# A change to a kernel

A Trainium2 kernel in raw Bass. Each change is traced through the code before it is run; then its result is given, and at the end why.

## The inputs

From the reference program:

~~~python
kernel_name = 'mk_flamingo_gated_d1_seqx_r4_6d0349'
~~~

The reference program's inputs, by name, type and shape:

~~~text
x: float32 [4, 512, 256]
ctx_1024: float32 [4, 1024, 256]
g_xattn: float32 [1]
g_ffn: float32 [1]
L0_xattn_Wq: float32 [256, 256]
L0_xattn_bq: float32 [256]
L0_xattn_Wk: float32 [256, 256]
L0_xattn_bk: float32 [256]
L0_xattn_Wv: float32 [256, 256]
L0_xattn_bv: float32 [256]
L0_xattn_Wo: float32 [256, 256]
L0_xattn_bo: float32 [256]
L0_ffn_gate_w: float32 [256, 8]
L0_ffn_gate_b: float32 [8]
L0_ffn_sw1: float32 [1, 256, 512]
L0_ffn_sb1: float32 [1, 512]
L0_ffn_sw2: float32 [1, 256, 256]
L0_ffn_sb2: float32 [1, 256]
L0_ffn_rw1: float32 [8, 256, 512]
L0_ffn_rb1: float32 [8, 512]
L0_ffn_rw2: float32 [8, 256, 256]
L0_ffn_rb2: float32 [8, 256]
~~~

## The kernel

This version passes the check below. Parts that the changes do not touch are left out, as marked.

~~~python
import math
from contextlib import ExitStack
import concourse.bass as bass
from concourse import mybir
F32 = mybir.dt.float32
F32R = mybir.dt.float32r
BF16 = mybir.dt.bfloat16
I32 = mybir.dt.int32
U32 = mybir.dt.uint32
ALU = mybir.AluOpType
ACT = mybir.ActivationFunctionType
X_AXIS = mybir.AxisListType.X
P = 128
NB, NQ, NK, D = 4, 512, 1024, 256
NH, DH = 16, 16
DT = D // P
QT = NQ // P
# ... lines 18 to 25 left out
NE = 9
NR = NE - 1
FF = 256
EARLY = 2
LATE = NE - EARLY
# ... lines 31 to 33 left out
REGION = NQ * NB + P
SPARES = NR - 1
SLOTS = NR * REGION + SPARES * P
TILES_R = NB * NQ * 2 // P + NR - 1
TAB = 40
ZG = 11
# ... lines 40 to 43 left out
BLK = 512
EPS = 1e-5
SCALE = 1.0 / DH ** 0.5
def build(nc, x, ctx_in, gates, wqkv, bqkv, wo, bo, gate_w, gate_b, wexp, b1, b2, ident, tri, out):
    dram = lambda name, shape, dt: nc.dram_tensor(name, shape, dt, kind="Internal").ap()
    q_parts = dram("q_parts", [NB, 3, D, NQ], BF16)
# ... lines 50 to 53 left out
    acc = dram("acc", [NB * NQ + (1 + SPARES) * P, D], F32)
    w_parts = dram("w_parts", [LATE, P, 2 * WCOLS], F32)
    b1_parts = dram("b1_parts", [3, NE * 4 * P], BF16)
    b2_parts = dram("b2_parts", [3, NE * D], BF16)
    with ExitStack() as es:
        sb = lambda name, shape, dt=F32, st=es: st.enter_context(nc.sbuf_tensor(name, shape, dt))
        ps = lambda name, shape, st=es: st.enter_context(nc.psum_tensor(name, shape, F32))
        sem = lambda name: es.enter_context(nc.semaphore(name))
# ... lines 62 to 66 left out
        zg = sb("zg", [P, ZG, ROW])
        sb("rest", [P, 2 * WCOLS - ZG * ROW])
        W0 = nc.sbuf_base
        sP = ExitStack()
        b2_r = sb("b2_r", [NE, D], F32, sP)
        b1_t = sb("b1_t", [NE * 4, P], F32, sP)
        b2_p = sb("b2_p", [NE, 3, D], BF16, sP)
        b1_p = sb("b1_p", [NE * 4, 3, P], BF16, sP)
        sP.close()
        sb("early_weights", [P, EARLY, WU, UNIT], F32R)
        strip = nc.alloc_sbuf_tensor_at("strip", [MROWS - SROWS, HG, NQ], BF16, offset=W0 + 8192)
# ... lines 78 to 88 left out
        b1_s = sb("b1_s", [P, NE, 4])
# ... lines 90 to 103 left out
        z_names = [("a_in", [P, QT, D], F32), ("zT0", [P, 2, DT, BLK], F32R), ("wo_s", [P, DT, D], F32),
                   ("aT", [P, DT, BLK], F32), ("zT1", [P, 2, DT, BLK], F32R), ("zT2", [P, 2, DT, BLK], F32R),
# ... lines 106 to 109 left out
                   ("slot_f", [P, 2 * QT], F32), ("slot_u", [P, NB, 2 * QT], U32), ("nt2", [P, 2, QT], F32),
                   ("tok", [P, NB * QT], U32), ("spare", [P, 1 + SPARES], U32)]
# ... lines 112 to 114 left out
        brow1 = sb("brow1", [P, NE, 2 * D], BF16, sZ)
        brow2 = sb("brow2", [P, NE, D], BF16, sZ)
        sZ.close()
        a_in, zT0, wo_s, aT, zT1, zT2, zx012, pt, small, cmp, rank, chosen, before, held, uone, slf, slot_f, slot_u, nt2, tok, spare = (
            sb(*a) for a in z_names)
        def lT(b):
            return a_in[0:NR, 0:2].rearrange("e t d -> e (t d)") if b < 3 else cmp[0:NR].rearrange("e a r n -> e (a r n)")
# ... lines 122 to 125 left out
        b_names = [("pr", [P, 4, HG, NQ], F32), ("vt", [P, NG, KT, HG * VW], F32), ("osb", [P, NQ], F32),
                   ("rden", [P, QT * HG], F32), ("ast", [P, 2, QT, HG * DH], F32)]
        pr, vt, osb, rden, ast = (sb(*b, sB) for b in b_names)
        a_last = vt[:, 0].rearrange("p k c -> p (k c)").rearrange("p (t d) -> p t d", d=D)
        over = sum(nbytes(a, t) for _, a, t in a_names) - sum(nbytes(a, t) for _, a, t in z_names + b_names)
# ... lines 131 to 147 left out
        fill = zg[:, ZG - 1]
        spare_ids = zg[:, ZG - 2, 0:SPARES * 8].rearrange("p (k c) -> p k c", c=8)
# ... lines 150 to 154 left out
        ids = sb("ids", [P, TAB], U32)
        LU = -(-(nc.sbuf_base - W0) // (4 * UNIT))
        wall = nc.alloc_sbuf_tensor_at("wall", [P, LU + LATE * WU, UNIT], F32R, offset=W0)
        kq_at = W0 + (LU + (LATE - NG) * WU) * 4 * UNIT
        assert kq_at >= B_END
        kq = nc.alloc_sbuf_tensor_at("kq", [MROWS, NG, HG * (NK + NQ)], BF16, offset=kq_at)
# ... lines 161 to 169 left out
        psS = ps("psS", [P, 2, NQ], pb)
        psO = ps("psO", [P, 2, NQ], pb)
        pb.close()
        psX = ps("psX", [P, 2, BLK])
        psH = ps("psH", [P, 2, 2, BLK])
        psY = ps("psY", [P, 2, BLK])
        psE = psO[:].rearrange("p a t -> p (a t)")
        psL = psO[:, 0]
        psZ, psR, psG, psQ = psX, psH[:, 0], psH[:, 1], psY
# ... lines 179 to 204 left out
        a_ld = sem("a_in"); at_full = sem("at_full"); at_ok = sem("at_ok")
        tail_c = sem("tail_in"); bo_in = sem("bo_in"); b_in = sem("bias_in"); bt_full = sem("bias_turned"); bt_ok = sem("bias_turn_copied"); bp_ok = sem("bias_parts"); bp_c = sem("bias_chain"); io_c = sem("index_chain"); bp_st = sem("bias_stored")
        xb_ok = sem("x_biased"); u_ok = sem("prefix_ok")
        wo_full = sem("wo_full"); wo_taken = sem("wo_taken"); zn_ok = sem("zn_ok"); zt_full = sem("zt_full")
        zt_hi = sem("zt_hi"); zt_ok = sem("zt_ok"); rch = sem("router_chain")
        lg_full = sem("lg_full"); lg_sb = sem("lg_sb"); lt_full = sem("lt_full")
# ... lines 211 to 217 stand in the diff
        wp_hi = sem("staged_hi"); wp_ok = sem("staged_lo"); wp_st = sem("staged_stored"); wl_ld = sem("late_weights_in")
        zg_ld = [sem(f"tile_in{s}") for s in range(ZG)]
        zz_full = sem("tile_turned"); zz_hi = sem("tile_hi"); zz_ok = sem("tile_ok")
        rh_full = sem("tile_h"); rs_ok = sem("tile_silu"); rg_ok = sem("tile_gated")
        rt_full = sem("tile_g_turned"); rt_hi = sem("tile_g_hi"); rt_ok = sem("tile_g_ok")
        id_ok = sem("tile_ids"); ry_full = sem("tile_y"); ry_ok = sem("tile_y_ok"); added = sem("tile_added"); issued = sem("tile_add_issued"); out_st = sem("out_stored")
        def w_at(e):
            return LU + WU * e if e < LATE else WU * (e - LATE)
        def raw_of(e):
            return (e + 1) % NE
# ... lines 228 to 233 left out
        def psB(b):
            return psX if b in (1, 2) else psY
# ... lines 236 to 263 left out
        def score_bank(s, j):
            if isinstance(s, int) and s >= TAIL and j >= 2:
                return psM[:, 1, (j - 2) * NQ:(j - 1) * NQ]
# ... lines 267 to 279 left out
        def _(sp):
# ... lines 281 to 296 left out
            def stores(b, load_next, beside=None):
# ... lines 298 to 302 left out
                for c in range(3):
# ... lines 304 to 311 left out
                    for m in range(DT):
                        sp.wait_ge(k_ok, 2 + 6 * b + 2 * c + m + 1)
                        dst = q_parts[b] if c == 2 else k_parts[b, :, :, c * BLK:(c + 1) * BLK]
                        sp.dma_start(dst[:, m * P:(m + 1) * P, :].rearrange("s p t -> p s t"),
# ... lines 316 to 389 left out
            sp.dma_start(a_in[:], attn[0]).then_inc(a_ld, 16)
            def load_output(b):
                sp.wait_ge(at_full, b)
                sp.dma_start(a_in[:], attn[b]).then_inc(a_ld, 16)
            sp.wait_ge(wp_st, 32 * LATE)
            for u in range(NG):
# ... lines 396 to 398 left out
                if u:
                    sp.wait_ge(s_full, HG * KT * (UNITS - NG + u))
                    late_weights(LATE - NG + u - 1, u - 1)
# ... lines 402 to 404 left out
            late_weights(LATE - 1, NG - 1)
            sp.wait_ge(pv_done, 4 + KT * UNITS)
            sp.wait_ge(bp_st, 16 * 6)
            sp.wait_ge(b2_ok, 1)
            sp.dma_start(b2_sh[0:3], b2_parts[:, NR * D:NE * D]).then_inc(b2_in, 16)
# ... lines 410 to 412 left out
            for e in range(1, LATE - NG):
                late_weights(e, NG + e)
            sp.wait_ge(fill_ok, 2)
            spare_rows = zs[NR * REGION:SLOTS].rearrange("(k p) c -> p k c", p=P)
            sp.dma_start(spare_rows[:, :, 0:264], fill[:, 0:264].unsqueeze(1).to_broadcast([P, SPARES, 264])).then_inc(fill_st, 16)
            sp.dma_start(spare_rows[:, :, 264:272], spare_ids).then_inc(fill_st, 16)
            def store_base(b):
                sp.wait_ge(y_taken, b + 1)
                sp.dma_start(acc[b * NQ:(b + 1) * NQ].rearrange("(t p) d -> p t d", p=P),
                             xs[:, b * QT:(b + 1) * QT]).then_inc(base_st, 16)
            sp.wait_ge(tab_ok, 1)
            for e in range(0, NR, 4):
# ... lines 425 to 431 stand in the diff
            sp.dma_start(brow2[0:3], b2_parts.rearrange("s (e c) -> s e c", e=NE)).then_inc(brow_ld, 16)
            store_base(1)
            sp.wait_ge(sc_last, 16 * 2 * QT)
            sp.wait_ge(fill_st, 16 * (2 + NR))
            sp.wait_ge(tab_ok, 2)
            sp.wait_ge(added, 16)
            def load_tile(i):
                if i >= ZG:
                    sp.wait_ge(ry_ok, i - ZG + 1)
                    sp.wait_ge(id_ok, i - ZG + 1)
                row, = table(mybir.EngineType.SP, T_ROW + i, 1, SLOTS - P)
                sp.dma_start(zg[:, i % ZG], zs[bass.ds(row, P)]).then_inc(zg_ld[i % ZG], 16)
            for i in range(4):
                load_tile(i)
            store_base(2)
            store_base(3)
            for i in range(4, TILES_R):
                load_tile(i)
            sp.wait_ge(added, 16 * (TILES_R + 1))
            for b in range(NB):
                sp.dma_start(out[b].rearrange("(p r) d -> p (r d)", p=P),
                             acc[b * NQ:(b + 1) * NQ].rearrange("(p r) d -> p (r d)", p=P)).then_inc(out_st, 16)
            sp.wait_ge(out_st, 16 * NB)
        @block.gpsimd
        def _(pool):
# ... lines 457 to 472 left out
            def split_max(n, parity):
                pool.wait_ge(mt_copied, n + 1)
                nc.gpsimd.tensor_tensor(msb[:, parity, 0], mcp[:], none[:].to_broadcast([HG * QT, P]), ALU.subtract).then_inc(m_chain, 1)
# ... lines 476 to 478 left out
                nc.gpsimd.tensor_tensor(msb[:, parity, 1], mcp[:], none[:].to_broadcast([HG * QT, P]), ALU.subtract).then_inc(m_chain, 1)
# ... lines 480 to 489 left out
            nc.gpsimd.dma_start(wraw[:, 0], wexp[raw_of(NE - 1)]).then_inc(raw_ld[0], 16)
            nc.gpsimd.dma_start(wraw[:, 1], wexp[raw_of(NE - 2)]).then_inc(raw_ld[1], 16)
# ... lines 492 to 511 left out
            nc.gpsimd.iota(tok[:], pattern=[[P, NB * QT]], base=0, channel_multiplier=1).then_inc(io_c, 1)
            nc.gpsimd.iota(spare[:], pattern=[[P, 1 + SPARES]], base=NB * NQ, channel_multiplier=1).then_inc(io_c, 1)
            nc.gpsimd.iota(i_raw[:, 0:NR], pattern=[[REGION // P, NR]], base=0, channel_multiplier=0).then_inc(io_c, 1)
            nc.gpsimd.iota(i_raw[:, NR:NR + P], pattern=[[1, P]], base=0, channel_multiplier=-1).then_inc(io_c, 1)
# ... lines 516 to 521 left out
            nc.gpsimd.tensor_tensor(bo_s, bo_s, tg[:, 0:1].to_broadcast([P, D]), ALU.mult).then_inc(u_ok, 1)
            pool.wait_ge(u_ok, 4)
            def bias_x(b):
                rows = xs[:, b * QT:(b + 1) * QT]
                nc.gpsimd.tensor_tensor(rows, rows, bo_s.unsqueeze(1).to_broadcast([P, QT, D]),
# ... lines 527 to 534 left out
            def stage(e):
                pool.wait_ge(raw_ld[0], 16 * (2 + e))
                nc.gpsimd.tensor_copy(wraw[:, 1].bitcast(F32R), wraw[:, 0]).then_inc(wp_hi, 1)
                pool.wait_ge(wp_hi, e + 1)
                nc.gpsimd.tensor_tensor(wraw[:, 0].bitcast(F32R), wraw[:, 0], wraw[:, 1], ALU.subtract).then_inc(wp_ok, 1)
                pool.wait_ge(wp_ok, e + 1)
                nc.gpsimd.dma_start(w_parts[e, :, 0:WCOLS], wraw[:, 1]).then_inc(wp_st, 16)
                nc.gpsimd.dma_start(w_parts[e, :, WCOLS:2 * WCOLS], wraw[:, 0]).then_inc(wp_st, 16)
# ... lines 543 to 548 stand in the diff
                if 3 <= n < 2 + LATE:
                    raw_in(n - 2)
                split_max(n + 1, (n + 1) % 2)
                if n < EARLY:
                    pool.wait_ge(raw_ld[n], 16)
                    prepare(n, NE - 1 - n, n)
                    if n == 1:
# ... lines 556 to 561 stand in the diff
                for k in range(2):
                    for t in range(QT):
                        nc.gpsimd.indirect_dma_start(
                            out=zs[:, :],
                            out_offset=bass.IndirectOffsetOnAxis(ap=slot_u[:, b, k * QT + t:k * QT + t + 1], axis=0),
                            in_=zx(b)[:, t], in_offset=None, bounds_check=SLOTS - 1).then_inc(sc_done if b < NB - 1 else sc_last, 16)
            pool.wait_ge(pv_done, 4 + KT * UNITS)
# ... lines 569 to 582 stand in the diff
            nc.gpsimd.iota(row_i[:, 64:64 + LAST_DRAIN + DRAIN], pattern=[[DRAIN, LAST_DRAIN // DRAIN + 1], [0, DRAIN]], base=0, channel_multiplier=0).then_inc(io_c, 1)
            nc.gpsimd.iota(row_i[:, 64 + LAST_DRAIN + DRAIN:], pattern=[[0, TAB + 2 - LAST_DRAIN - DRAIN]], base=LAST_DRAIN, channel_multiplier=0).then_inc(io_c, 1)
            pool.wait_ge(io_c, 9)
# ... lines 586 to 595 stand in the diff
                if i % 4 == 0:
                    waits = add_waits(mybir.EngineType.Pool, T_WAIT + i, 4)
                pool.wait_ge(ry_ok, i + 1)
                pool.wait_ge(id_ok, i + 1)
                if i % DRAIN == 0 and i <= LAST_DRAIN:
                    pool.wait_ge(added, 16 * (i + 1))
                else:
                    pool.wait_ge(added, waits[i % 4])
                nc.gpsimd.indirect_dma_start(
                    out=acc[:, :], out_offset=bass.IndirectOffsetOnAxis(ap=ids[:, i:i + 1], axis=0),
                    in_=ysb[:, i % YB], in_offset=None, bounds_check=NB * NQ + (1 + SPARES) * P - 1, compute_op=ALU.add,
                    engine_sem=issued).then_inc(added, 16)
        @block.scalar
        def _(act):
# ... lines 610 to 625 left out
            def biased(b, c):
                for m in range(DT):
                    act.wait_ge(f_full, 6 + 6 * b + 2 * c + m + 1)
                    act.wait_ge(qk_st[c], 32 * (b + 1))
                    nc.scalar.activation(parts[:, c, m, 0], psF[:, m], ACT.Identity,
# ... lines 631 to 691 left out
                        if k == KT - 1 and j == 1:
                            act.wait_ge(pv_done, 4 + KT * (n + 1))
                            nc.scalar.copy(osb[:], psO[:, u % 2]).then_inc(o_copied, 1)
                    for f, b_r in beside_attention.get(router_stage(u, k, last), ()):
                        f(b_r)
# ... lines 697 to 703 stand in the diff
                for k in range(DT):
                    nc.scalar.copy(zT(b)[:, 0, k], psX[:, k]).then_inc(zt_hi, 1)
            def r_logits(b):
                act.wait_ge(lg_full, b + 1)
                act.wait_ge(at_full, max(b + 1, 3))
                if b == 3:
                    act.wait_ge(cw_ok, b)
                nc.scalar.activation(lT(b), (psL if b < 3 else psX[:, 0])[0:NR], ACT.Identity, bias=gb_s[:, 0:1]).then_inc(lg_sb, 1)
            def r_exp(b):
                act.wait_ge(d_ok, b + 1)
# ... lines 714 to 720 stand in the diff
            for u in range(NG):
                unit_exps(NB - 1, u, True)
            def silu(b, j):
                act.wait_ge(h_full, 2 * b + j + 1)
                if b:
                    act.wait_ge(gl_ok, 2 * b - 1 + j)
                nc.scalar.activation(g[:, j], psH[:, j, 0], ACT.Silu, bias=b1_s[:, 0, j:j + 1]).then_inc(sil_ok, 1)
            def gated_high(b, j):
                if b > 1:
                    act.wait_ge(w2_done, b - 1)
                elif b:
# ... lines 732 to 752 stand in the diff
            silu(3, 0)
            silu(3, 1)
            gated_high(3, 0)
            gated_high(3, 1)
# ... lines 757 to 770 left out
            def tile_out(i):
                e, = table(mybir.EngineType.Activation, T_E + i, 1, NE - 1)
# ... lines 773 to 775 left out
                nc.scalar.activation(ysb[:, i % YB], psQ[:, i % 2, 0:D], ACT.Identity,
                                     scale=zg[:, i % ZG, bass.ds(e + D, 1)]).then_inc(ry_ok, 1)
# ... lines 778 to 790 left out
        def _(dve):
# ... lines 792 to 796 left out
            def variances(rows, base):
# ... lines 798 to 800 left out
                chain(last, base + 1)
# ... lines 802 to 804 left out
                chain(last, base + 2)
                V.tensor_scalar(veps[:], mv[:, :, 1], EPS, None, ALU.add).then_inc(var_ok, 1)
            def normalise(rows, dst, done, nth, base):
                dve.wait_ge(std_ok, nth)
                chain(V.reciprocal(rstd[:], std[:]), base + 1)
                chain(V.tensor_tensor(nt[:], rstd[:], rstd[:], ALU.mult), base + 2)
                chain(V.tensor_tensor(nt[:], nt[:], veps[:], ALU.mult), base + 3)
                chain(V.tensor_scalar(nt[:], nt[:], -0.5, 1.5, ALU.mult, ALU.add), base + 4)
                chain(V.tensor_tensor(rstd[:], rstd[:], nt[:], ALU.mult), base + 5)
                for t in range(QT):
                    last = V.tensor_scalar(dst[:, t], rows(t), mv[:, t, 0:1], rstd[:, t:t + 1],
# ... lines 816 to 856 left out
            A_LINKS = 2 + 5
            def phase_a(b, last):
                base = b * A_LINKS + 7
# ... lines 860 to 862 left out
                if not last:
                    dve.wait_ge(x_in, 16 * (NB - 1))
                    variances(x_rows(b + 1), base)
                    residues(b, 1)
                    low(b + 1, 0)
                    normalise(x_rows(b + 1), zA, z_ok, b + 2, base + 2)
# ... lines 869 to 876 left out
            V.tensor_copy(b1_t[:], psO[0:NE * 4, 0, 0:P]).then_inc(bt_ok, 1)
# ... lines 878 to 892 left out
            def unit(b, u, last):
# ... lines 894 to 905 left out
                if last:
                    V.tensor_tensor(a_last[:, :, u * HG * DH:(u + 1) * HG * DH].rearrange("p t (h d) -> p t h d", d=DH),
                                    psO[:, u % 2].rearrange("p (t h v) -> p t h v", h=HG, v=VW)[:, :, :, 0:DH],
                                    rden[:].rearrange("p (t h) -> p t h", h=HG).unsqueeze(3).to_broadcast([P, QT, HG, DH]),
# ... lines 910 to 912 left out
                V.tensor_tensor(ast[:, u % 2].rearrange("p t (h d) -> p (t h) d", d=DH), o[:, :, 0:DH],
                                rden[:].unsqueeze(2).to_broadcast([P, QT * HG, DH]), ALU.mult).then_inc(o_taken, 1)
# ... lines 915 to 919 left out
            def r_sum(b):
                rows = xs[:, b * QT:(b + 1) * QT]
                dve.wait_ge(wo_full, b + 1)
                dve.wait_ge(xb_ok, b + 1)
                V.scalar_tensor_tensor(out=rows, in0=(psX if b < 3 else psY)[:].rearrange("p a (t d) -> p (a t) d", d=D), scalar=tg[:, 0:1],
                                       in1=rows, op0=ALU.mult, op1=ALU.add).then_inc(wo_taken, 1)
                dve.wait_ge(wo_taken, b + 1)
                for t in range(QT):
                    last = V.bn_stats(stats[:, t], xs[:, b * QT + t])
                link(last)
                for t in range(QT):
                    last = V.bn_aggr(mv[:, t], stats[:, t])
                link(last)
            def r_scale(b):
                link(V.tensor_scalar(veps[:], mv[:, :, 1], EPS, None, ALU.add))
                link(V.tensor_scalar(nt[:].bitcast(I32), veps[:].bitcast(I32), 1, None, ALU.logical_shift_right))
                link(V.tensor_scalar(rstd[:].bitcast(I32), nt[:].bitcast(I32), -1.0, 1597463007.0, ALU.mult, ALU.add))
                for _ in range(3):
                    link(V.scalar_tensor_tensor(out=nt2[:, 0], in0=rstd[:], scalar=-0.5, in1=rstd[:], op0=ALU.mult, op1=ALU.mult))
                    link(V.tensor_tensor(nt2[:, 1], nt2[:, 0], veps[:], ALU.mult))
                    link(V.scalar_tensor_tensor(out=rstd[:], in0=nt2[:, 1], scalar=1.5, in1=rstd[:], op0=ALU.add, op1=ALU.mult))
                for t in range(QT):
                    last = V.tensor_scalar(zx(b)[:, t, 0:D], xs[:, b * QT + t], mv[:, t, 0:1], rstd[:, t:t + 1],
                                           ALU.subtract, ALU.mult)
                last.then_inc(zn_ok, 1)
            def r_low(b):
                for k in range(DT):
                    dve.wait_ge(zt_hi, 2 * b + k + 1)
                    V.tensor_tensor(zT(b)[:, 1, k], psX[:, k], zT(b)[:, 0, k].bitcast(F32), ALU.subtract).then_inc(zt_ok, 1)
            def r_shift(b):
                dve.wait_ge(lt_full, b + 1)
                lg = (psL if b < 3 else psX[:, 1])[:, 0:QT * NR].rearrange("p (t e) -> p t e", e=NR)
                link(V.tensor_reduce(small[:, 0], lg, X_AXIS, ALU.max, negate=True))
                V.tensor_tensor(pt[:, 0], lg, small[:, 0].unsqueeze(2).to_broadcast([P, QT, NR]),
                                ALU.add).then_inc(d_ok, 1)
            def r_choose(b):
                dve.wait_ge(ex_ok, b + 1)
                dve.wait_ge(xb_ok, NB)
                link(V.tensor_reduce(small[:, 1], pt[:, 1], X_AXIS, ALU.add))
                link(V.reciprocal(small[:, 2], small[:, 1]))
                link(V.tensor_tensor(pt[:, 2], pt[:, 1], small[:, 2].unsqueeze(2).to_broadcast([P, QT, NR]), ALU.mult))
                other = pt[:, 2].unsqueeze(2).to_broadcast([P, QT, NR, NR])
                own = pt[:, 2].unsqueeze(3).to_broadcast([P, QT, NR, NR])
                more, tie = (cmp[:, i].rearrange("p (t r) n -> p t r n", r=NR) for i in range(2))
                V.tensor_tensor(more, other, own, ALU.is_gt)
                link(V.tensor_tensor(tie, other, own, ALU.is_equal))
                link(V.tensor_tensor(tie, tie, trimask[:].unsqueeze(1).to_broadcast([P, QT, NR, NR]), ALU.mult))
                link(V.tensor_tensor(cmp[:, 0], cmp[:, 0], cmp[:, 1], ALU.add))
                link(V.tensor_reduce(rank[:], cmp[:, 0], X_AXIS, ALU.add))
                link(V.tensor_scalar(chosen[:], rank[:], 1.5, None, ALU.is_lt))
                link(V.scalar_tensor_tensor(out=pt[:, 3].rearrange("p t e -> p (t e)"), in0=rank[:], scalar=1.5,
                                            in1=pt[:, 2].rearrange("p t e -> p (t e)"), op0=ALU.is_lt, op1=ALU.mult))
                V.tensor_scalar(zx(b)[:, :, D:D + NR], pt[:, 3], tg[:, 1:2], None, ALU.mult)
                V.tensor_copy(zx(b)[:, :, D + NR:ROW].bitcast(U32),
                              tok[:, b * QT:(b + 1) * QT].unsqueeze(2).to_broadcast([P, QT, NR])).then_inc(cw_ok, 1)
                if b < NB - 1:
                    link(V.tensor_reduce(held[:], chosen[:].rearrange("p (t e) -> p e t", e=NR), X_AXIS, ALU.add))
                    link(V.tensor_tensor(before[:, b + 1], before[:, b], held[:], ALU.add))
            def r_slots(b):
                dve.wait_ge(px_full, b + 1)
                dve.wait_ge(cw_ok, b + 1)
                flat = psX[:, 1, 0:QT * NR]
                V.scalar_tensor_tensor(out=oh[:, 0].rearrange("p t e -> p (t e)"), in0=rank[:], scalar=0.5, in1=flat,
                                       op0=ALU.is_lt, op1=ALU.mult)
                link(V.scalar_tensor_tensor(out=oh[:, 1].rearrange("p t e -> p (t e)"), in0=rank[:], scalar=1.0, in1=flat,
                                            op0=ALU.is_equal, op1=ALU.mult))
                link(V.tensor_reduce(slot_f[:], oh.rearrange("p k t e -> p (k t) e"), X_AXIS, ALU.add))
                V.tensor_copy(slot_u[:, b], slot_f[:]).then_inc(sl_ok, 1)
            def r_counts():
                count = psX[0:1, 1, QT * NR:(QT + 1) * NR]
# ... lines 990 to 992 left out
            def r_table():
                thr, order, drained = rowc[:, 0:16], rowc[:, 16:16 + TAB], rowc[:, 64:64 + TAB]
                room = cmp[0:1].rearrange("o a r n -> o (a r n)")
                need = room[:, 0:NR * 16].rearrange("o (e j) -> o e j", j=16)
                n_t, ends, n_e = tf[:, 0, 0:NR], tf[:, 0, NR:2 * NR], tf[:, 0, 2 * NR:3 * NR]
                e_f, gone, at = tf[:, 1], tf[:, 2], tf[:, 3]
                link(V.tensor_tensor(need, n_e.unsqueeze(2).to_broadcast([1, NR, 16]),
                                     thr.unsqueeze(1).to_broadcast([1, NR, 16]), ALU.is_gt))
                link(V.tensor_reduce(n_t, need, X_AXIS, ALU.add))
                tri_u = room[:, 0:NR * NR].rearrange("o (r n) -> o r n", n=NR)
                link(V.tensor_tensor(tri_u, n_t.unsqueeze(1).to_broadcast([1, NR, NR]), trimask[0:1], ALU.mult))
                link(V.tensor_reduce(ends, tri_u, X_AXIS, ALU.add))
                link(V.tensor_tensor(ends, ends, n_t, ALU.add))
            def r_table_rest():
# ... lines 1007 to 1011 left out
                link(V.tensor_tensor(over, ends.unsqueeze(1).to_broadcast([1, TAB, NR]),
                                     order.unsqueeze(2).to_broadcast([1, TAB, NR]), ALU.is_le))
                link(V.tensor_reduce(e_f, over, X_AXIS, ALU.add))
                link(V.tensor_tensor(over, over, ends.unsqueeze(1).to_broadcast([1, TAB, NR]), ALU.mult))
# ... lines 1016 to 1021 left out
                link(V.tensor_scalar(at, e_f, LATE - 0.5, -float(LU + LATE * WU), ALU.is_gt, ALU.mult))
                link(V.tensor_scalar(at, at, float(LU), None, ALU.add))
                V.scalar_tensor_tensor(out=tab[:, T_W:T_W + TAB], in0=e_f, scalar=float(WU), in1=at,
                                       op0=ALU.mult, op1=ALU.add).then_inc(tab_ok, 1)
                link(V.scalar_tensor_tensor(out=gone, in0=e_f, scalar=NR - 0.5, in1=gone, op0=ALU.is_lt, op1=ALU.mult))
                link(V.tensor_tensor(gone, gone, drained, ALU.max))
# ... lines 1028 to 1034 stand in the diff
            dve.wait_ge(tail_c, 16)
            dve.wait_ge(tanh_ok, 1)
            dve.wait_ge(u_ok, 4)
            for u in range(NG):
                unit(NB - 1, u, True)
            def gate(b, j):
                dve.wait_ge(sil_ok, 2 * b + j + 1)
                V.scalar_tensor_tensor(out=g[:, j], in0=psH[:, j, 1], scalar=b1_s[:, 0, 2 + j:3 + j],
                                       in1=g[:, j], op0=ALU.add, op1=ALU.mult).then_inc(g_ok, 1)
            def gated_low(b, j):
                dve.wait_ge(gh_ok, 2 * b + j + 1)
                hi, lo = g_parts(b)
                V.tensor_tensor(lo[:, j], g[:, j], hi[:, j].bitcast(F32), ALU.subtract).then_inc(gl_ok, 1)
            def base(b):
                dve.wait_ge(w2_done, b + 1)
# ... lines 1050 to 1081 stand in the diff
            base(2)
            base(3)
            def tile_low(i):
                dve.wait_ge(zz_hi, i + 1)
                V.tensor_tensor(zgT[:, i % 2, 1], psZ[:, i % 2, 0:D].rearrange("p (k t) -> p k t", k=DT),
                                zgT[:, i % 2, 0].bitcast(F32), ALU.subtract).then_inc(zz_ok, 1)
                V.tensor_copy(ids[:, i:i + 1], zg[:, i % ZG, 264:265].bitcast(U32)).then_inc(id_ok, 1)
# ... lines 1089 to 1105 left out
        def _(pe):
# ... lines 1107 to 1114 left out
            def turn_max(n, parity, tiles, first=False):
                pe.wait_ge(m_free, 2 + tiles)
                if not first:
# ... lines 1118 to 1132 left out
            def project(b, c):
# ... lines 1134 to 1149 left out
                for m in range(DT):
# ... lines 1151 to 1157 left out
                    if m == 0 and c == 2 and isinstance(b, int) and b == NB - 1:
                        turn_max(0, 0, TILES, first=True)
# ... lines 1160 to 1168 left out
            tr(psO[0:NE * 4, 0, 0:P], b1_s[:].rearrange("p e m -> p (e m)"), idn[:]).then_inc(bt_full, 1)
# ... lines 1170 to 1179 left out
            def score_tile(s, slot, kt, j):
                if isinstance(s, int) and s >= TAIL:
                    if s == TAIL and j >= 2:
                        pe.wait_ge(m_free, 2 + UNITS * TILES)
                    elif s == TAIL:
# ... lines 1185 to 1247 left out
                    fin = tr(psO[:, u % 2, t * P:(t + 1) * P], osb[:, t * P:(t + 1) * P], idn[:])
                fin.then_inc(ot_full, 1)
            def r_attn(b):
                if b < NB - 1:
# ... lines 1252 to 1268 stand in the diff
                                  start=(k == 0), stop=(k == DT - 1))
                last.then_inc(wo_full, 1)
            def r_turn(b):
                pe.wait_ge(zn_ok, b + 1)
                pe.wait_ge(wo_taken, max(b + 1, 3))
                pe.wait_ge(zt_ok, 2 * b)
                for k in range(DT):
                    for t in range(QT):
                        last = tr(psX[:, k, t * P:(t + 1) * P], zx(b)[:, t, k * P:(k + 1) * P], idn[:])
                last.then_inc(zt_full, 1)
            def r_logits(b):
                pe.wait_ge(zt_ok, 2 * b + 2)
                if b == 0:
                    pe.wait_ge(o_taken, UNITS)
                elif b < 3:
                    pe.wait_ge(d_ok, b)
                for i, (wt, part) in enumerate(((gwH, 0), (gwL, 0), (gwH, 1))):
                    for k in range(DT):
                        last = mm((psL if b < 3 else psX[:, 0])[0:NR], wt[:, k], zT(b)[:, part, k], start=(i == 0 and k == 0),
                                  stop=(i == 2 and k == DT - 1))
                last.then_inc(lg_full, 1)
            def r_lturn(b):
                pe.wait_ge(lg_sb, b + 1)
                for t in range(QT):
                    last = mm((psL if b < 3 else psX[:, 1])[:, t * NR:(t + 1) * NR], lT(b)[:, t * P:(t + 1) * P], idn[0:NR, 0:NR],
                              start=True, stop=True)
                last.then_inc(lt_full, 1)
            def r_prefix(b):
                pe.wait_ge(cw_ok, b + 1)
                if b < 3:
                    pe.wait_ge(zt_ok, 6)
                    pe.wait_ge(sl_ok, b)
                else:
                    pe.wait_ge(d_ok, NB)
                at = psX[:, 1, 0:QT * NR].rearrange("p (t e) -> p t e", e=NR)
                of = chosen[:].rearrange("p (t e) -> p t e", e=NR)
                mm(at, uone[:, 0], of, start=True, stop=False)
                for t in range(QT - 1):
                    mm(at[:, t + 1:], uone[:, 1], of[:, t:t + 1].to_broadcast([P, QT - 1 - t, NR]), start=False, stop=False)
                last = mm(at, uone[:, 1], before[:, b:b + 1].to_broadcast([P, QT, NR]), start=False, stop=True)
                if b == NB - 1:
                    total = psX[:, 1, QT * NR:(QT + 1) * NR]
                    mm(total, uone[:, 1], before[:, b], start=True, stop=False)
                    for t in range(QT):
                        last = mm(total, uone[:, 1], of[:, t], start=False, stop=(t == QT - 1))
# ... lines 1314 to 1321 stand in the diff
            for u in range(NG):
                unit(NB - 1, u, True)
            SH = NE - 1
            def second(b):
                pe.wait_ge(gl_ok, 2 * b + 2)
                if b == 0:
                    pe.wait_ge(b2_in, 16)
                    pe.wait_ge(wo_taken, NB)
                elif b == 1:
                    pe.wait_ge(tab_ok, 1)
                elif b == 2:
                    pe.wait_ge(y_taken, 2)
                else:
                    pe.wait_ge(y_taken, 1)
                for t in range(QT):
                    to = psB(b)[:, t // 2, (t % 2) * D:(t % 2 + 1) * D]
                    mm(to, uone[:, 1], b2_sh[:], start=True, stop=False)
                    for i, (part, gp) in enumerate(((0, 0), (1, 0), (0, 1))):
                        for k in range(DT):
                            last = mm(to, g_parts(b)[gp][:, k, t * P:(t + 1) * P],
# ... lines 1342 to 1374 stand in the diff
            def tile_turn(i):
                pe.wait_ge(zg_ld[i % ZG], 16 * (i // ZG + 1))
                if i >= 2:
                    pe.wait_ge(zz_ok, i - 1)
                for k in range(DT):
                    last = tr(psZ[:, i % 2, k * P:(k + 1) * P], zg[:, i % ZG, k * P:(k + 1) * P], idn[:])
                last.then_inc(zz_full, 1)
            def tile_first(i):
# ... lines 1383 to 1386 left out
                mm(psR[:, i % 2], uone[:, 1], brow1[:, bass.ds(e, 1)].rearrange("s a c -> s (a c)"), start=True, stop=False)
# ... lines 1388 to 1400 left out
            def tile_second(i):
# ... lines 1402 to 1407 left out
                mm(psQ[:, i % 2, 0:D], uone[:, 1], brow2[:, bass.ds(e, 1)].rearrange("s a c -> s (a c)"), start=True, stop=False)
# ... lines 1409 to 1415 left out
            def tile_load(i, n):
                w = table(mybir.EngineType.PE, T_W + i, n, LU + LATE * WU - WU)
                e = table(mybir.EngineType.PE, T_E + i, n, NE - 1)
                for j in range(n):
                    tile_regs[i + j] = w[j], e[j]
            pe.wait_ge(tab_ok, 2)
            tile_load(0, 8)
# ... lines 1423 to 1429 stand in the diff
                if i < TILES_R:
                    tile_first(i)
                    if i % 4 == 3 and i + 5 < TILES_R:
                        tile_load(i + 5, 4)
# ... lines 1434 to 1439 left out
def kernel(x, ctx_1024, g_xattn, g_ffn, L0_xattn_Wq, L0_xattn_bq, L0_xattn_Wk, L0_xattn_bk, L0_xattn_Wv,
# ... lines 1441 to 1453 left out
    arrays = {
# ... lines 1455 to 1462 left out
        "b1": b1.reshape(NE, 4, P).transpose(2, 0, 1),
# ... lines 1464 to 1471 left out
    out = nc.dram_tensor("out", (NB, NQ, D), F32, kind="ExternalOutput").ap()
# ... lines 1473 to 1475 left out
~~~

## The check

Each version is built for the chip and then run in the instruction-level simulator with its race detector on. The run must end, and the outputs must be finite and agree with the reference within bounds. A version can fail by a data race, a semaphore race, a deadlock, NaN or inf, wrong values, a read of memory that it has not written, or a refusal by the build. The simulator fills memory that was never written with NaN and refuses most reads of bytes that still belong to an earlier tile.

## Change 1, to the kernel above

~~~diff
--- before.py
+++ after.py
@@ -211,7 +211,7 @@
         d_ok = sem("d_ok"); ex_ok = sem("ex_ok"); cw_ok = sem("cw_ok")
         px_full = sem("px_full"); sl_ok = sem("slots_ok"); sc_done = sem("scattered"); sc_last = sem("scattered_last")
         tab_ok = sem("table_ok"); fill_ok = sem("fill_ok"); fill_c = sem("fill_chain"); fill_st = sem("fill_stored"); b2_in = sem("shared_bias_in")
-        brow_ld = sem("brow_in"); brow_ok = sem("brow_blank"); b2_ok = sem("shared_bias_blank")
+        brow_ld = sem("brow_in"); b2_ok = sem("shared_bias_blank")
         h_full = sem("h_full"); sil_ok = sem("sil_ok"); g_ok = sem("g_ok")
         gh_ok = sem("gh_ok"); gl_ok = sem("gl_ok"); w2_done = sem("w2_done")
         y_taken = sem("y_taken"); base_st = sem("base_stored")
@@ -425,7 +425,10 @@
                 for row in table(mybir.EngineType.SP, e, 4, SLOTS - P):
                     sp.dma_start(zs[bass.ds(row, P)], fill).then_inc(fill_st, 16)
             store_base(0)
-            sp.wait_ge(brow_ok, 2)
+            sp.wait_ge(h_full, 6)
+            sp.wait_ge(sc_done, 16 * 2 * QT * (NB - 1))
+            for rows_of, n in ((brow1, 2 * D), (brow2, D)):
+                sp.dma_start(rows_of[3:P].bitcast(F32), fill[3:P, 0:n // 2].unsqueeze(1).to_broadcast([P - 3, NE, n // 2])).then_inc(brow_ld, 16)
             b1_rows = b1_parts.rearrange("s (e c) -> s e c", e=NE)
             sp.dma_start(brow1[0:3, 0:NR], b1_rows[:, 1:NE]).then_inc(brow_ld, 16)
             sp.dma_start(brow1[0:3, NR:NE], b1_rows[:, 0:1]).then_inc(brow_ld, 16)
@@ -543,6 +546,15 @@
             def raw_in(e):
                 pool.wait_ge(wp_st, 32 * e)
                 nc.gpsimd.dma_start(wraw[:, 0], wexp[raw_of(e)]).then_inc(raw_ld[0], 16)
+            def blank_rows():
+                pool.wait_ge(wp_st, 32 * LATE)
+                nc.gpsimd.memset(fill, 0.0).then_inc(fill_c, 1)
+                pool.wait_ge(fill_c, 1)
+                nc.gpsimd.tensor_copy(fill[:, 264:272].bitcast(U32), spare[:, 0:1].to_broadcast([P, 8])).then_inc(fill_ok, 1)
+                nc.gpsimd.tensor_copy(spare_ids.bitcast(U32), spare[:, 1:1 + SPARES].unsqueeze(2).to_broadcast([P, SPARES, 8])).then_inc(fill_ok, 1)
+                pool.wait_ge(fill_ok, 2)
+                nc.gpsimd.dma_start(acc[NB * NQ:].rearrange("(k p) d -> p k d", p=P),
+                                    fill[:, 0:D].unsqueeze(1).to_broadcast([P, 1 + SPARES, D])).then_inc(added, 16)
             for n in range(UNITS - 1):
                 if n >= UNITS - NG:
                     bias_x(n - UNITS + NG)
@@ -556,6 +568,8 @@
                         raw_in(0)
                 elif n < 2 + LATE:
                     stage(n - 2)
+                elif n == 3 + LATE:
+                    blank_rows()
             bias_x(NB - 1)
             def scatter(b):
                 pool.wait_ge(sl_ok, b + 1)
@@ -569,14 +583,6 @@
             nc.gpsimd.memset(b2_sh[:], 0.0).then_inc(b2_ok, 1)
             scatter(0)
             scatter(1)
-            pool.wait_ge(wp_st, 32 * LATE)
-            nc.gpsimd.memset(fill, 0.0).then_inc(fill_c, 1)
-            pool.wait_ge(fill_c, 1)
-            nc.gpsimd.tensor_copy(fill[:, 264:272].bitcast(U32), spare[:, 0:1].to_broadcast([P, 8])).then_inc(fill_ok, 1)
-            nc.gpsimd.tensor_copy(spare_ids.bitcast(U32), spare[:, 1:1 + SPARES].unsqueeze(2).to_broadcast([P, SPARES, 8])).then_inc(fill_ok, 1)
-            pool.wait_ge(fill_ok, 2)
-            nc.gpsimd.dma_start(acc[NB * NQ:].rearrange("(k p) d -> p k d", p=P),
-                                fill[:, 0:D].unsqueeze(1).to_broadcast([P, 1 + SPARES, D])).then_inc(added, 16)
             nc.gpsimd.iota(row_i[:, 0:16], pattern=[[P, 16]], base=0, channel_multiplier=0).then_inc(io_c, 1)
             nc.gpsimd.iota(row_i[:, 16:16 + TAB], pattern=[[1, TAB]], base=0, channel_multiplier=0).then_inc(io_c, 1)
             nc.gpsimd.iota(row_i[:, 16 + TAB:64], pattern=[[REGION, NR]], base=0, channel_multiplier=0).then_inc(io_c, 1)
@@ -586,10 +592,6 @@
             nc.gpsimd.tensor_copy(rowc[:], row_i).then_inc(u_ok, 1)
             scatter(2)
             scatter(3)
-            pool.wait_ge(h_full, 6)
-            pool.wait_ge(sc_done, 16 * 2 * QT * (NB - 1))
-            nc.gpsimd.memset(brow1[:].rearrange("p e c -> p (e c)").bitcast(F32), 0.0).then_inc(brow_ok, 1)
-            nc.gpsimd.memset(brow2[:].rearrange("p e c -> p (e c)").bitcast(F32), 0.0).then_inc(brow_ok, 1)
             pool.wait_ge(base_st, 16 * NB)
             pool.wait_ge(tab_ok, 3)
             for i in range(TILES_R):
@@ -697,7 +699,7 @@
             def r_attn(b):
                 act.wait_ge(at_full, b + 1)
                 for k in range(DT):
-                    nc.scalar.activation(aT[:, k], (psX if b < 3 else psY)[:, k], ACT.Identity,
+                    nc.scalar.activation(aT[:, k], (psX if b < 3 else psH[:, 1])[:, k], ACT.Identity,
                                          bias=bq_s[:, 2, k:k + 1]).then_inc(at_ok, 1)
             def r_high(b):
                 act.wait_ge(zt_full, b + 1)
@@ -714,7 +716,7 @@
                 nc.scalar.activation(pt[:, 1], pt[:, 0], ACT.Exp).then_inc(ex_ok, 1)
             beside_attention = {0: ((r_attn, 0),), 2: ((r_attn, 1),), 4: ((r_attn, 2),), 6: ((r_high, 0),), 7: ((r_logits, 0),),
                                 8: ((r_high, 1),), 9: ((r_exp, 0), (r_logits, 1)), 10: ((r_high, 2),),
-                                11: ((r_exp, 1), (r_logits, 2))}
+                                11: ((r_exp, 1),), 12: ((r_logits, 2),)}
             with act.Fori(0, NB - 1) as b:
                 for u in range(NG):
                     unit_exps(b, u, False)
@@ -732,21 +734,21 @@
                     act.wait_ge(h_full, 4)
                 act.wait_ge(g_ok, 2 * b + j + 1)
                 nc.scalar.copy(g_parts(b)[0][:, j], g[:, j]).then_inc(gh_ok, 1)
+            r_attn(3)
             r_exp(2)
             nc.scalar.activation(warm[:], tg_in[:, 1:2], ACT.Silu)
-            r_attn(3)
             silu(0, 0)
+            silu(0, 1)
             gated_high(0, 0)
-            silu(0, 1)
+            r_high(3)
             silu(1, 0)
-            r_high(3)
             gated_high(0, 1)
+            r_logits(3)
             silu(1, 1)
             gated_high(1, 0)
-            r_logits(3)
             r_exp(3)
+            silu(2, 0)
             gated_high(1, 1)
-            silu(2, 0)
             silu(2, 1)
             gated_high(2, 0)
             gated_high(2, 1)
@@ -1028,7 +1030,7 @@
                 V.tensor_scalar(tab[:, T_WAIT:T_WAIT + TAB], gone, 1.0, 16.0, ALU.add, ALU.mult).then_inc(tab_ok, 1)
             beside_attention = {1: ((r_sum, 0), (r_scale, 0)), 3: ((r_sum, 1), (r_scale, 1)), 5: ((r_sum, 2),), 6: ((r_low, 0), (r_scale, 2)),
                                 8: ((r_shift, 0), (r_low, 1)), 9: ((r_choose, 0),), 10: ((r_shift, 1), (r_low, 2)),
-                                11: ((r_slots, 0), (r_choose, 1)), 12: ((r_shift, 2), (r_slots, 1))}
+                                11: ((r_slots, 0),)}
             with dve.Fori(0, NB - 1) as b:
                 for u in range(NG):
                     unit(b, u, False)
@@ -1050,32 +1052,35 @@
                 rows = xs[:, b * QT:(b + 1) * QT]
                 V.scalar_tensor_tensor(out=rows, in0=psB(b)[:].rearrange("p a (t d) -> p (a t) d", d=D), scalar=tg[:, 1:2],
                                        in1=rows, op0=ALU.mult, op1=ALU.add).then_inc(y_taken, 1)
+            r_choose(1)
+            r_shift(2)
+            r_slots(1)
             r_choose(2)
+            r_sum(3)
+            gate(0, 0)
             r_slots(2)
-            gate(0, 0)
+            r_scale(3)
             gated_low(0, 0)
-            r_sum(3)
-            r_scale(3)
             gate(0, 1)
+            r_low(3)
             gate(1, 0)
-            r_low(3)
             gated_low(0, 1)
-            gated_low(1, 0)
             gate(1, 1)
             r_shift(3)
+            gated_low(1, 0)
             r_choose(3)
+            gated_low(1, 1)
             r_slots(3)
             r_counts()
-            gated_low(1, 1)
             gate(2, 0)
+            base(0)
             gate(2, 1)
-            r_table()
-            r_table_rest()
-            base(0)
             gated_low(2, 0)
             gated_low(2, 1)
+            r_table()
+            base(1)
+            r_table_rest()
             gate(3, 0)
-            base(1)
             gate(3, 1)
             gated_low(3, 0)
             gated_low(3, 1)
@@ -1252,17 +1257,18 @@
                     pe.wait_ge(a_ld, 16 * (b + 1))
                 else:
                     pe.wait_ge(o_taken, UNITS + 1)
-                    pe.wait_ge(d_ok, b)
                 if b:
                     pe.wait_ge(wo_taken, b)
                     pe.wait_ge(at_ok, 2 * b)
-                src, dst = (a_in, psX) if b < NB - 1 else (a_last, psY)
+                src, dst = (a_in, psX) if b < NB - 1 else (a_last, psH[:, 1])
                 for k in range(DT):
                     for t in range(QT):
                         last = tr(dst[:, k, t * P:(t + 1) * P], src[:, t, k * P:(k + 1) * P], idn[:])
                 last.then_inc(at_full, 1)
             def r_wo(b):
                 pe.wait_ge(at_ok, 2 * b + 2)
+                if b == NB - 1:
+                    pe.wait_ge(d_ok, b)
                 for t in range(QT):
                     for k in range(DT):
                         last = mm((psX if b < 3 else psY)[:, t // 2, (t % 2) * D:(t % 2 + 1) * D], aT[:, k, t * P:(t + 1) * P], wo_s[:, k],
@@ -1314,8 +1320,7 @@
                 last.then_inc(px_full, 1)
             beside_attention = {0: ((r_attn, 0),), 1: ((r_wo, 0),), 2: ((r_attn, 1),), 3: ((r_wo, 1),), 4: ((r_attn, 2),),
                                 5: ((r_wo, 2),), 6: ((r_turn, 0),), 7: ((r_logits, 0),), 8: ((r_lturn, 0), (r_turn, 1)),
-                                9: ((r_logits, 1),), 10: ((r_lturn, 1), (r_turn, 2)), 11: ((r_prefix, 0), (r_logits, 2)),
-                                12: ((r_lturn, 2), (r_prefix, 1))}
+                                9: ((r_logits, 1),), 10: ((r_lturn, 1), (r_turn, 2)), 12: ((r_prefix, 0),)}
             with pe.Fori(0, NB - 1) as b:
                 for u in range(NG):
                     unit(b, u, False)
@@ -1342,33 +1347,39 @@
                                       w2(SH, part)[:, DT * k:DT * (k + 1)].rearrange("p a c -> p (a c)"),
                                       start=False, stop=(i == 2 and k == DT - 1))
                 last.then_inc(w2_done, 1)
-            def first(b, j):
-                if b:
+            def first(b, j, halves=(0, 1)):
+                if b and 0 in halves:
                     pe.wait_ge(g_ok, 2 * (b - 1) + j + 1)
-                for ab in range(2):
+                for ab in halves:
                     m = 2 * ab + j
                     for i, (wp, zp) in enumerate(((0, 0), (1, 0), (0, 1))):
                         for k in range(DT):
                             last = mm(psH[:, j, ab], w1(SH, wp)[:, 4 * k + m], zT(b)[:, zp, k],
                                       start=(i == 0 and k == 0), stop=(i == 2 and k == DT - 1))
-                last.then_inc(h_full, 1)
+                if 1 in halves:
+                    last.then_inc(h_full, 1)
+            r_logits(2)
+            r_attn(3)
+            r_lturn(2)
             pe.wait_ge(w_ok, EARLY)
-            r_attn(3)
-            first(0, 0)
+            first(0, 0, (0,))
+            r_prefix(1)
+            first(0, 0, (1,))
+            r_wo(3)
             r_prefix(2)
-            r_wo(3)
             first(0, 1)
             first(1, 0)
             r_turn(3)
-            first(1, 1)
+            first(1, 1, (0,))
             r_logits(3)
+            first(1, 1, (1,))
             r_lturn(3)
             first(2, 0)
+            second(0)
+            r_prefix(3)
             first(2, 1)
-            r_prefix(3)
-            second(0)
+            second(1)
             first(3, 0)
-            second(1)
             first(3, 1)
             second(2)
             second(3)
@@ -1423,7 +1434,7 @@
             pe.wait_ge(y_taken, NB - 1)
             pe.wait_ge(g_ok, 2 * NB)
             pe.wait_ge(wl_ld, 16 * LATE)
-            pe.wait_ge(brow_ld, 48)
+            pe.wait_ge(brow_ld, 80)
             tile_turn(0)
             tile_turn(1)
             for i in range(TILES_R + 2):
~~~

### Trace

1. Hunks in order.
- Semaphore list: `brow_ok` goes.
- SP: `wait_ge(brow_ok, 2)` becomes waits on `h_full` 6 and `sc_done`, plus two DMAs from `fill` into `brow1[3:P]` and `brow2[3:P]`, on `brow_ld`.
- Pool: `blank_rows()` (fill, spare ids, `acc` tail) moves to n == 3 + LATE; the old block and the two brow memsets go.
- ACT: `r_attn(3)` reads `psH[:, 1]`; `r_logits(2)` moves to stage 12; the tail is reordered.
- DVE: stage 12 is emptied into the tail; the tail is reordered.
- PE: `r_attn(3)` writes `psH[:, 1]`; its `d_ok` wait moves to `r_wo(3)`; `r_prefix(0)` moves to stage 12; `first` gains halves; tail reordered; `brow_ld` target 48 to 80.

2. `brow_ok` and `brow_ld` counts. The only printed `brow_ok` wait and both its increments are removed together. `brow_ld` gets two blanking DMAs, two b1 loads and one b2 load: 5 × 16 = 80. PE waits 80, the full total. Partitions 3..127 and 0..2 are disjoint, so no write overlap. Closed.

3. Shapes of the blanking DMAs. `brow1` is [128, 9, 512] bf16; bitcast gives [125, 9, 256] fp32, and the source is `fill[3:P, 0:256]` broadcast over 9. `brow2` gives [125, 9, 128]. The memset zeroes `fill`, and only 264:272 is overwritten with ids, so the source is zero. SP has already passed `fill_ok` 2. Both sides are fp32, so no cast; start partition 3 is a DMA operand. Legal and initialised.

4. Is the destination free? Pool formerly waited `h_full` 6 and `sc_done` 16·2·4·3 = 384 before writing the same bytes; SP now waits the same two. In the new PE order `h_full` 6 is still `first(2, 1)`, after all of `first(0..2)`, and after turns 0 to 2. The layout lines 112 to 114 are left out; on the printed waits the guard is unchanged.

5. `blank_rows` earlier. LATE = 7, so it runs at n = 10; `stage(e)` runs at n = 2..8, e = 0..6, and the last `raw_in` is n = 8. `wp_st` 32·7 is reached by stages 0..6 alone, so its wait can be met. It covers the stored halves of `wraw`. The iota of `spare` stands before the loop; whether an `io_c` wait follows is in lines left out. `fill_c`, `fill_ok` and `added` totals are unchanged.

6. Who reads `fill`, and when is it overwritten? `fill = zg[:, ZG - 1]`, that is slot 10. Its overwriter is `load_tile(10)`: `zg[:, i % ZG]` with i = 10, and TILES_R = 32 + 7 = 39, so it runs. Its wait `ry_ok` is under `if i >= ZG`, so i = 10 carries none. Readers: the `zs` stores, closed by SP's `fill_st` 16·(2 + NR); the `acc` tail DMA, closed by SP's `added` 16; and now the two blanking DMAs, which signal only `brow_ld`.

7. Does any SP wait cover `brow_ld`? After the blanking SP waits `y_taken` 2, `sc_last`, `fill_st`, `tab_ok` 2, `added` 16, then `y_taken` 3 and 4 in `store_base(2)` and `store_base(3)`, then loads tiles 4..10. `y_taken` comes from DVE `base`, fed by PE `second`; PE waits `brow_ld` 80 only after `second(3)`. `sc_last` and `added` 16 come from Pool DMAs that do not touch `brow_ld`. The first SP wait descending from PE's `brow_ld` wait is `ry_ok` 1 at i = 11, one tile late.

8. Could the common SP queue order them? The Trainium skill, on DMA, says a transfer is spread over k engines, k dividing the slowest dimension, that nothing orders DMAs across engines, and that the ordering available is the completion semaphore. The blanking spans 125 partitions, so k = 5; the tile load spans 128, so k = 16. The bytes of one partition may therefore go through different engines. The read of `fill[3:P, 0:256]` and the write of `zg[:, 10]` stand unordered. In time the gap is long, but a detector that follows semaphores sees no edge. This is a finding.

9. PSUM for `r_attn(3)`. It now writes both banks of `psH[:, 1]` after `o_taken` UNITS + 1, so after the last attention output. ACT reads them and raises `at_ok` to 8. The next writer is `first(0, 1)`, after `r_wo(3)` on PE, which waits `at_ok` 8. `first(0, 0)` uses `psH[:, 0]`, other banks. Closed. `r_wo(3)` writes `psY`; by the shape of the views `psL` appears to share it, and its last reader `r_shift(2)` raises `d_ok` to 3, waited there.

10. Stages. ACT `r_logits(2)` at stage 12 waits `lg_full` 3, which PE raises after its unit loop. The beside call stands after the j loop with the `osb` copy. If stage 12 is the last k of the last unit, PE gets its copy first; `router_stage` is left out. DVE `r_slots(0)` at stage 11 waits for PE's stage 12 `r_prefix(0)`, which needs `cw_ok` 1 and `zt_ok` 6 from DVE stages 9 and 10. No printed line shows a cycle.

11. Tail by hand, first trips. PE `r_logits(2)`, `r_attn(3)`, `r_lturn(2)` (`lg_sb` 3). DVE `r_choose(1)` gives `cw_ok` 2, PE `r_prefix(1)` (`sl_ok` 1) gives `px_full` 2, and DVE `r_shift(2)` gives `d_ok` 3 for `r_wo(3)`. DVE `r_slots(1)` precedes `r_choose(2)`, so `rank` and `chosen` are used before replacement. PE `r_prefix(2)` needs `cw_ok` 3 and `sl_ok` 2. All arrive.

12. Middle. `first(1, 0)` needs `g_ok` 1; `r_turn(3)` needs `zn_ok` 4, and `r_scale(3)` follows `r_slots(2)`, so `psX[:, 1]` is read. `first(1, 1, (0,))` needs `g_ok` 2; the second half skips the wait but follows it in PE order. `silu(1, 1)` needs `gl_ok` 2 and `h_full` 4; DVE `gated_low(0, 1)` precedes `gate(1, 1)`. `r_exp(3)` needs `d_ok` 4, reached before `r_choose(3)`. `silu(2, 0)` needs `gl_ok` 3, given before `r_choose(3)`.

13. Last. `r_prefix(3)` gives `px_full` 4; `second(1)` waits `gl_ok` 4 and `tab_ok` 1 before reusing `psX`. `gate(2, 1)` needs `sil_ok` 6, and `first(2, 1)` precedes `second(1)`. `second(2)` needs `y_taken` 2, `base(1)` needs `w2_done` 2, `gated_high(3, j)` needs `w2_done` 2. No loop of waits.

14. The reorderings and bank moves hold by their waits, with stage placement unseen. The fault met first is step 7: the blanking read of slot 10 has no completion wait on SP before `load_tile(10)` overwrites it. The forecast is a data race in SBUF, with the doubt that same-queue DMAs may be treated as ordered.

Verdict before the run: it fails with a data race (chance of passing: 33 in 100).

### Result

The version failed with a data race.

~~~text
RaceCondition: Single-core race (core 0)
WRITE(zg) without proper synchronization with prior op READ(zg) that updates brow_in to 16, but this WRITE only waited on brow_in >= 0. Both are SDMA packets (numbered per (queue, engine) ring, over the whole run, in the order their producers registered them): prior is packets on HWDGE queue of SP (qSPDynamicHW) engines 0,1,2,3,4 (#368 on engine 0); current is packets on HWDGE queue of SP (qSPDynamicHW) engines 0,1,2,3,4,5,6,7,8,9,10,11,12,13,14,15 (#386 on engine 0): the two DMAs spray these bytes over their engines differently (or the simulator does not know which engine moves which byte of  [cut]
Prior Instruction I-606 :  SP DMACopy wait:S[scattered]>=384 out=[dt.float32@brow1_set+6912:[[2304, 125], [256, 9], [1, 256]]] in=[dt.float32@zg_set+11696:[[2992, 125], [0, 9], [1, 256]]] queue=qSPDynamicHW mode=Copy oob_is_err=True cce_op=AluOpType.bypass single_packet=False ant_dge_precooked=False  update:S[brow_in]+=16
Current Instruction I-708 :  SP DMACopy out=[dt.float32@zg_set+2720:[[2992, 128], [1, 272]], R64[SP_bcreg0_lo:SP_bcreg0_hi]] in=[dt.float32@zs_set:R[SP_tmp_706][[272, 128], [1, 272]], R64[SP_bcreg0_lo:SP_bcreg0_hi]] queue=qSPDynamicHW mode=Copy oob_is_err=True cce_op=AluOpType.bypass single_packet=False ant_dge_precooked=True  update:S[tile_in10]+=16
~~~

## Trying a fix

Steps 7 and 8 found it. I-606 is the `brow1` blanking: its source, 11696 = 3·2992 + 10·272, is `fill[3:P]`, signalled by `brow_in`. I-708 overwrites slot 10 at 2720, signalling `tile_in10`. SP needs a `brow_ld` wait, which also covers the `brow2` blanking.

~~~diff
--- before.py
+++ after.py
@@ -439,4 +439,5 @@
             sp.wait_ge(tab_ok, 2)
             sp.wait_ge(added, 16)
+            sp.wait_ge(brow_ld, 80)
             def load_tile(i):
                 if i >= ZG:
~~~

All five `brow_ld` transfers are issued earlier on SP, so the count 80 is reachable and only complete when both reads of `fill` have ended; every tile load then follows them. PE's own wait for 80 stays. SP had passed `y_taken` 4 before the reported load, so most of the reordered tail has already run clean. What remains is a fault in the tile loop that this race hid, which seems unlikely because its code is unchanged. Chance of passing: 87 in 100.

The patched version passed the check.

The run confirms that the wait for 80 closes the reported race and that nothing hidden behind it fails in the check; the patched version was not run on a chip. The patch cures the fault but adds more order than needed: tiles 0 to 9 and `store_base(2)` and `store_base(3)` also wait, though `load_tile(10)` is the first load that overwrites `fill`. The change otherwise stays whole.

## Why change 1 failed

The deciding rule, stated by the message and by the Trainium skill's DMA page, is that sharing a queue does not order two DMAs spread over different engines; a wait on the earlier one's completion semaphore does. Before the change Pool memsets blanked both buffers without reading `fill`, and its earlier readers were covered by SP's waits on `fill_st` and `added`. On a chip (not run) nothing guarantees this order, but many transfers and waits lie between, so actual harm is unclear.

The trace in hindsight. The forecast before the first run was right, and by the real cause. Steps 6 to 8 decided it and hold. Step 14's doubt, that same-queue DMAs might count as ordered, is settled: they do not for this pair. Step 9's `psL` sharing is a guess from shapes; steps 4, 5 and 10 and the source of `tab_ok` 1 in step 13 rest on left-out lines. The patched version keeps those orders and passes.

To carry over. When a change makes a DMA read a buffer that is also a slot of a load ring, look for a wait on that DMA's own completion semaphore, on the issuing engine or on another engine whose later signal the load waits for, before the load of that slot; sharing the issuing queue does not order two DMAs spread over different engines.
